# A change to a kernel

A Trainium2 kernel in Tile for eight cores. Each change is traced through the code before it is run; then its result is given, and at the end why.

## The inputs

From the reference program:

~~~python
kernel_name = 'mk_macaron_d2_jaxref_r8_10a10f'
~~~

The reference program's inputs, by name, type and shape, before any split over the cores:

~~~text
L0_attn_x: bfloat16 [8, 256, 128]
L0_attn_gamma: bfloat16 [128]
L0_attn_beta: bfloat16 [128]
L0_attn_W_in: bfloat16 [128, 256]
L0_attn_conv_w: bfloat16 [3, 1, 128]
L0_attn_conv_b: bfloat16 [128]
L0_attn_W_xp: bfloat16 [128, 64]
L0_attn_W_Bg: bfloat16 [128, 16]
L0_attn_W_Cg: bfloat16 [128, 16]
L0_attn_W_dt: bfloat16 [64, 128]
L0_attn_b_dt: bfloat16 [128]
L0_attn_W_Bp: bfloat16 [16, 128]
L0_attn_W_Cp: bfloat16 [16, 128]
L0_attn_A: bfloat16 [128]
L0_attn_D_skip: bfloat16 [128]
L0_attn_W_out: bfloat16 [128, 128]
L0_ffn_Wr1: bfloat16 [128, 32]
L0_ffn_br1: bfloat16 [32]
L0_ffn_Wr2: bfloat16 [32, 8]
L0_ffn_br2: bfloat16 [8]
L0_ffn_Ws1: bfloat16 [128, 512]
L0_ffn_bs1: bfloat16 [512]
L0_ffn_Ws2: bfloat16 [512, 128]
L0_ffn_bs2: bfloat16 [128]
L0_ffn_We1: bfloat16 [8, 128, 512]
L0_ffn_be1: bfloat16 [8, 512]
L0_ffn_We2: bfloat16 [8, 512, 128]
L0_ffn_be2: bfloat16 [8, 128]
L1_attn_splat_positions: bfloat16 [64, 128]
L1_attn_splat_log_scales: bfloat16 [64]
L1_attn_splat_amplitudes: bfloat16 [64]
L1_attn_Wv: bfloat16 [128, 128]
L1_attn_Wo: bfloat16 [128, 128]
L1_ffn_W_r: bfloat16 [128, 128]
L1_ffn_W_k: bfloat16 [128, 128]
L1_ffn_W_v: bfloat16 [128, 128]
L1_ffn_mu_r: bfloat16 [128]
L1_ffn_mu_k: bfloat16 [128]
~~~

## The kernel

This version passes the check below.

~~~python
import math
import concourse.bass as bass
import concourse.tile as tile
from concourse import mybir
F32 = mybir.dt.float32
BF16 = mybir.dt.bfloat16
F16 = mybir.dt.float16
U32 = mybir.dt.uint32
ALU = mybir.AluOpType
ACT = mybir.ActivationFunctionType
AX = mybir.AxisListType
E = mybir.EngineType
LNEXP = "natural_log_exp_and_others"
SILU = "silu_and_others"
def input_shard_spec():
    return {"L0_attn_x": (("core_a", "core_b", "hbm"), None, None)}
def kernel(tc, ins, outs):
    nc = tc.nc
    V, S, G, T, SP = nc.vector, nc.scalar, nc.gpsimd, nc.tensor, nc.sync
    with (
        tc.tile_pool(name="sb", bufs=1) as sb,
        tc.tile_pool(name="hp", bufs=5) as hp,
        tc.tile_pool(name="wk", bufs=2) as wk,
        tc.tile_pool(name="ps", bufs=1, space=bass.MemoryType.PSUM) as ps,
        tc.manual_schedule(engines={E.Activation, E.SP, E.DVE, E.PE, E.Pool}),
    ):
        def st(shape, dt, name):
            return sb.tile(shape, dt, name=name)
        def big():
            return ps.tile([128, 4, 256], F32, name="psA", tag="A", bufs=2)
        def mid(shape=(128, 2, 256), dt=F32):
            return ps.tile(list(shape), dt, name="psB", tag="B", bufs=2)
        def pst(tag, shape, dt=F32):
            return ps.tile(shape, dt, name="ps" + tag, tag=tag, bufs=2)
        def row(n):
            return ins[n].rearrange("(o i) -> o i", o=1)
        xb = st([128, 2, 128], BF16, "xb")
        SP.dma_start(out=xb[:], in_=ins["L0_attn_x"][0].rearrange("(p j) d -> p j d", j=2))
        S.preload_act_table_set(LNEXP)
        vecs = st([8, 128], BF16, "vecs")
        vnames = ("L0_attn_gamma", "L0_attn_beta", "L0_attn_conv_b", "L0_attn_b_dt", "L0_attn_A", "L0_attn_D_skip",
                  "L1_ffn_mu_r", "L1_ffn_mu_k")
        w1raw = st([128, 9, 512], BF16, "w1raw")
        w2 = st([128, 9, 512], BF16, "w2")
        bc = st([128, 9, 512], BF16, "bc")
        wr1 = st([128, 32], BF16, "wr1")
        wr1bc = st([128, 32], BF16, "wr1bc")
        def load_w1(a, b):
            src = ins["L0_ffn_Ws1"].rearrange("(o d) i -> d o i", o=1) if a == 8 else \
                ins["L0_ffn_We1"][a:b].rearrange("e d i -> d e i")
            SP.dma_start(out=w1raw[:, a:b, :], in_=src)
        def load_w2(a, b):
            src = ins["L0_ffn_Ws2"].rearrange("(p c) n -> p (c n)", c=4) if a == 8 else \
                ins["L0_ffn_We2"][a:b].rearrange("e (p c) n -> p e (c n)", c=4)
            SP.dma_start(out=w2[:, 8, :] if a == 8 else w2[:, a:b, :], in_=src)
        def load_bc(a, b):
            if a == 8:
                SP.dma_start(out=bc[:, 8, :], in_=ins["L0_ffn_Ws1"][127:128, :].partition_broadcast(128))
                return
            SP.dma_start(out=bc[:, a:b, :],
                         in_=ins["L0_ffn_We1"][a:b, 127:128, :].rearrange("e o i -> (o e) i").partition_broadcast(128))
        NB = 2
        load_w1(0, 1)
        load_w1(1, 3)
        SP.dma_start(out=wr1[:], in_=ins["L0_ffn_Wr1"][:, :])
        SP.dma_start(out=wr1bc[:], in_=ins["L0_ffn_Wr1"][127:128, :].partition_broadcast(128))
        load_bc(2, 4)
        load_w1(3, 4)
        load_w2(0, 2)
        load_w1(4, 6)
        load_bc(4, 6)
        load_w2(2, 4)
        load_w1(6, 8)
        load_bc(6, 8)
        load_w2(4, 6)
        load_w1(8, 9)
        load_bc(8, 9)
        load_w2(6, 8)
        load_w2(8, 9)
        w_in = st([128, 256], BF16, "w_in")
        SP.dma_start(out=w_in[:], in_=ins["L0_attn_W_in"][:, :])
        cwb = st([128, 3, 128], BF16, "cwb")
        SP.dma_start(out=cwb[:], in_=ins["L0_attn_conv_w"].rearrange("k o d -> (o k) d").partition_broadcast(128))
        w_out = st([128, 128], BF16, "w_out")
        SP.dma_start(out=w_out[:], in_=ins["L0_attn_W_out"][:, :])
        for i in (0, 1, 2, 3, 6, 7):
            SP.dma_start(out=vecs[i:i + 1, :], in_=row(vnames[i]))
        lw = st([128, 5, 128], BF16, "lw")
        lnames = ("L1_ffn_W_r", "L1_ffn_W_k", "L1_ffn_W_v", "L1_attn_Wv", "L1_attn_Wo")
        for i in range(4):
            SP.dma_start(out=lw[:, i, :], in_=ins[lnames[i]][:, :])
        spl = st([64, 128], BF16, "spl")
        SP.dma_start(out=spl[:], in_=ins["L1_attn_splat_positions"][:, :])
        SP.dma_start(out=lw[:, 4, :], in_=ins[lnames[4]][:, :])
        load_bc(0, 2)
        wz = st([128, 512], BF16, "wz")
        V.memset(wz[:], 0.0)
        w1z = st([128, 512], F16, "w1z")
        V.memset(w1z[:], 0.0)
        def warm(n):
            p = mid((128, 512))
            for _ in range(n):
                T.matmul(p[:], wz[:, 0:128], wz[:], start=True, stop=True)
        warm(8)
        eps1 = st([128, 2], F32, "eps1")
        V.memset(eps1[:, 0:1], 1e-5)
        V.memset(eps1[:, 1:2], 1e-10)
        xnT_F = [st([128, 256], F16, f"xnTF{i}") for i in range(2)]
        rh = [st([128, 256], F32, f"rh{i}") for i in range(2)]
        wgs = [st([128, 2, 128], F32, f"wg{i}") for i in range(2)]
        wgTs = [st([128, 2, 128], F16, f"wgT{i}") for i in range(2)]
        wr1d = st([128, 128], F16, "wr1d")
        wr2 = st([128, 8], F32, "wr2")
        V.memset(wr1d[:], 0.0)
        V.memset(wr2[:], 0.0)
        def zero_pad(eng, i):
            eng.memset(rh[i][:], 0.0)
            eng.memset(rh[i][32:33, :], 1.0)
            eng.memset(xnT_F[i][96:128, :], 1.0)
            eng.memset(wgs[i][:], 0.0)
            eng.memset(wgs[i][:, :, 8:9], 0.5)
        zero_pad(V, 0)
        iota = st([128, 2, 8], F32, "iota")
        for e in range(8):
            V.memset(iota[:, :, e:e + 1], float(e))
        def eye(dt, name):
            t = st([128, 128], dt, name)
            G.memset(t[:], 0.0)
            G.affine_select(out=t[:], in_=t[:], compare_op=ALU.not_equal, fill=1.0, base=0,
                            pattern=[[-1, 128]], channel_multiplier=1)
            return t
        idh = eye(F16, "idh")
        b1c = st([128, 4], F32, "b1c")
        G.dma_start(out=b1c[:], in_=ins["L0_ffn_be1"][0].rearrange("(p c) -> p c", c=4))
        G.dma_start(out=w1z[127:128, :], in_=ins["L0_ffn_be1"][1:2, :])
        G.dma_start(out=wr1d[127:128, 0:32], in_=row("L0_ffn_br1"))
        G.dma_start(out=wr2[0:32, :], in_=ins["L0_ffn_Wr2"][:, :])
        G.dma_start(out=wr2[32:33, :], in_=row("L0_ffn_br2"))
        w1 = st([128, 9, 512], F16, "w1")
        G.dma_start(out=w1[127:128, 0:8, :], in_=ins["L0_ffn_be1"].rearrange("(o e) i -> o e i", o=1))
        G.dma_start(out=w1[127:128, 8, :], in_=row("L0_ffn_bs1"))
        idf = eye(F32, "idf")
        wcat = st([128, 112], BF16, "wcat")
        G.dma_start(out=wcat[:, 0:64], in_=ins["L0_attn_W_xp"][:, :])
        G.dma_start(out=wcat[:, 64:80], in_=ins["L0_attn_W_Bg"][:, :])
        G.dma_start(out=wcat[:, 96:112], in_=ins["L0_attn_W_Cg"][:, :])
        wup = st([112, 128], BF16, "wup")
        G.dma_start(out=wup[0:64, :], in_=ins["L0_attn_W_dt"][:, :])
        G.dma_start(out=wup[64:80, :], in_=ins["L0_attn_W_Bp"][:, :])
        G.dma_start(out=wup[96:112, :], in_=ins["L0_attn_W_Cp"][:, :])
        b2 = st([9, 128], F16, "b2")
        G.dma_start(out=b2[0:8, :], in_=ins["L0_ffn_be2"][:, :])
        G.dma_start(out=b2[8:9, :], in_=row("L0_ffn_bs2"))
        b2d = st([128, 128], F16, "b2d")
        G.memset(b2d[:], 0.0)
        G.memset(wgTs[0][:], 0.0)
        G.tensor_tensor(w1[0:127, 8, :], w1raw[0:127, 8, :], bc[0:127, 8, :], ALU.subtract)
        G.tensor_scalar(b2d[0:9, :], b2[:], 2.0, None, ALU.mult)
        idb = st([128, 128], BF16, "idb")
        G.tensor_copy(idb[:], idf[:])
        for i in (4, 5):
            G.dma_start(out=vecs[i:i + 1, :], in_=row(vnames[i]))
        winf = st([128, 128], F32, "winf")
        wconv = st([128, 3, 128], F32, "wconv")
        for k in range(3):
            G.tensor_tensor(wconv[:, k, :], w_in[:, 0:128], cwb[:, k, :], ALU.mult)
        G.tensor_copy(winf[:], w_in[:, 128:256])
        woutf = st([128, 128], F32, "woutf")
        G.tensor_copy(woutf[:], w_out[:])
        xT = st([128, 258], F32, "AxT")
        G.memset(xT[:, 0:1], 0.0)
        G.memset(xT[:, 257:258], 0.0)
        la = st([64, 2], F32, "la")
        for i, n in enumerate(("L1_attn_splat_log_scales", "L1_attn_splat_amplitudes")):
            G.dma_start(out=la[:, i:i + 1], in_=ins[n].rearrange("(p o) -> p o", o=1))
        ones = st([128, 128], F32, "ones")
        G.memset(ones[:], 1.0)
        onesh = st([128, 64], F16, "onesh")
        G.memset(onesh[:], 1.0)
        G.memset(wgTs[1][:], 0.0)
        zero_pad(G, 1)
        ge = st([128, 2, 128], BF16, "ge")
        G.memset(ge[:], 0.0)
        a2 = st([128, 1], F32, "a2")
        G.memset(a2[:], 0.0)
        cm = {}
        for n in "KL":
            cm[n] = st([128, 257], F16, n + "xh")
            G.memset(cm[n][:, 0:1], 0.0)
        Kxt = st([128, 257], F32, "Kxt")
        G.memset(Kxt[:, 0:1], 0.0)
        v1 = st([128, 2, 129], BF16, "v1")
        G.memset(v1[:, :, 128:129], 1.0)
        def pair(shape, dt, name):
            return [st(shape, dt, f"{name}{j}") for j in range(2)]
        def stats(x, name):
            mv = pair([128, 2], F32, name + "mv")
            bs = [wk.tile([128, 6], F32, name="bs", tag="bs") for _ in range(2)]
            for j in range(2):
                V.bn_stats(bs[j][:], x[:, j, :])
            for j in range(2):
                V.bn_aggr(mv[j][:], bs[j][:])
            return mv
        def rstd_of(mv, name, a=1.0, which=0):
            l, r = pair([128, 1], F32, name + "ln"), pair([128, 1], F32, name + "rs")
            for j in range(2):
                S.activation(l[j][:], mv[j][:, 1:2], ACT.Ln, bias=eps1[:, which:which + 1], scale=a)
            for j in range(2):
                S.activation(r[j][:], l[j][:], ACT.Exp, scale=-0.5)
            return r, l
        def normalize(x, mv, r, dt, name):
            xn = pair([128, 128], dt, name + "xn")
            for j in range(2):
                V.tensor_scalar(xn[j][:], x[:, j, :], mv[j][:, 0:1], r[j][:], ALU.subtract, ALU.mult)
            return xn
        def transpose2(xn, dt, tag="B"):
            p = [pst(tag, [128, 128], dt) for _ in range(2)]
            for j in range(2):
                T.transpose(p[j][:], xn[j][:], (idh if dt == F16 else idf)[:])
            return p
        def tview(ap):
            return ap.rearrange("q (p j) -> q j p", j=2)
        def derive_w1(e):
            V.tensor_tensor(w1[0:127, e, :], w1raw[0:127, e, :], bc[0:127, e, :], ALU.subtract)
        def moe(x, idx, first, steps, fill, prep=None):
            nm = f"F{idx}"
            mv = stats(x, nm)
            r, _ = rstd_of(mv, nm)
            S.preload_act_table_set(SILU)
            fill()
            xn = normalize(x, mv, r, F16, nm)
            if first:
                V.tensor_tensor(wr1d[0:127, 0:32], wr1[0:127, :], wr1bc[0:127, :], ALU.subtract)
            p = transpose2(xn, F16)
            xnT = xnT_F[idx]
            if first:
                xnP = st([128, 256], F16, nm + "xnP")
                for j in range(2):
                    V.tensor_copy(xnP[:, j * 128:(j + 1) * 128], p[j][:])
            for j in range(2):
                V.tensor_copy(xnT[0:127, j * 128:(j + 1) * 128], p[j][0:127])
            pr = mid((128, 256))
            lg = st([128, 2, 8], F32, nm + "lg")
            m8 = st([128, 2, 8], F32, nm + "m8")
            i8 = st([128, 2, 8], U32, nm + "i8")
            dd = st([128, 2, 8], F32, nm + "dd")
            ex = st([128, 2, 8], F32, nm + "ex")
            dn = st([128, 2, 8], F32, nm + "dn")
            sm = st([128, 2], F32, nm + "sm")
            q = st([128, 2], F32, nm + "q")
            sel = st([128, 2, 2, 8], F32, nm + "sel")
            sel2 = st([128, 2, 2, 8], F32, nm + "sel2")
            wg = wgs[idx]
            def router1():
                T.matmul(pr[:], wr1d[:], xnT[:], start=True, stop=True)
                if first:
                    V.tensor_scalar(rh[idx][0:32, :], pr[0:32, :], 0.0, None, ALU.max)
                else:
                    S.activation(rh[idx][0:32, :], pr[0:32, :], ACT.Relu)
            def router2():
                pl = mid((128, 2, 8))
                for j in range(2):
                    T.matmul(pl[:, j, :], rh[idx][:, j * 128:(j + 1) * 128], wr2[:], start=True, stop=True)
                V.tensor_copy(lg[:], pl[:])
                for j in range(2):
                    V.max(m8[:, j, :], lg[:, j, :])
                V.tensor_tensor(dd[:], m8[:], m8[:, :, 0:1].broadcast_to([128, 2, 8]), ALU.subtract)
            def tanh1():
                S.activation(ex[:], dd[:], ACT.Tanh, scale=0.5)
            def gates():
                i8f = st([128, 2, 2], F32, nm + "i8f")
                for j in range(2):
                    V.max_index(i8[:, j, :], m8[:, j, :], lg[:, j, :])
                V.tensor_scalar(dn[:], ex[:], -1.0, 1.0, ALU.mult, ALU.add)
                V.tensor_copy(i8f[:], i8[:, :, 0:2])
                V.reciprocal(dn[:], dn[:])
                V.tensor_tensor(sel[:, 0, :, :], iota[:], i8f[:, :, 0:1].broadcast_to([128, 2, 8]), ALU.is_equal)
                V.scalar_tensor_tensor(ex[:], ex[:], 1.0, dn[:], ALU.add, ALU.mult)
                V.tensor_tensor(sel[:, 1, :, :], iota[:], i8f[:, :, 1:2].broadcast_to([128, 2, 8]), ALU.is_equal)
                V.reduce_sum(sm[:], ex[:], axis=AX.X)
                V.tensor_tensor(sel2[:, 0, :, :], sel[:, 0, :, :], sel[:, 1, :, :], ALU.add)
                V.reciprocal(sm[:], sm[:])
                V.tensor_tensor(sel2[:, 1, :, :], sel[:, 0, :, :], sel[:, 1, :, :], ALU.subtract)
                V.scalar_tensor_tensor(q[:], ex[:, :, 1], 1.0, sm[:], ALU.subtract, ALU.mult)
                V.tensor_scalar(sel2[:], sel2[:], 0.25, None, ALU.mult)
            def gates_final():
                S.activation(q[:], q[:], ACT.Tanh, scale=-0.25)
                for j in range(2):
                    V.scalar_tensor_tensor(wg[:, j, 0:8], sel2[:, 1, j, :], q[:, j:j + 1], sel2[:, 0, j, :],
                                           ALU.mult, ALU.add)
            acc = st([128, 2, 128], F32, nm + "acc")
            wgT = wgTs[idx]
            hh, pas = {}, {}
            def layer1(e):
                raw = first and e < NB
                w, xs = (w1raw, xnP) if raw else (w1, xnT)
                if raw and e == 0:
                    pa = pas[e] = [t[:, i, :] for t in [pst("Y", [128, 2, 256]) for _ in range(2)] for i in range(2)]
                else:
                    pas[e] = big()
                    pa = [pas[e][:, c, :] for c in range(4)]
                for c in range(4) if raw and e == 0 else (0, 2, 1, 3):
                    lw_ = w[:, e, :].rearrange("q (p c) -> q c p", c=4)[:, c, :]
                    T.matmul(pa[c], lw_, xs[:], start=True, stop=not (raw and e == 1))
                    if raw and e == 1 and c in (2, 3):
                        for b in (c - 2, c):
                            T.matmul(pa[b], w1z.rearrange("q (p c) -> q c p", c=4)[:, b, :], xnT[:],
                                     start=False, stop=True)
            def silu(e):
                pa = pas[e]
                h = hh[e] = hp.tile([128, 4, 256], F16, name="h", tag="h")
                if first and e == 0:
                    for c in range(4):
                        S.activation(h[:, c, :], pa[c], ACT.Silu, bias=b1c[:, c:c + 1])
                elif e == 8:
                    for j in range(2):
                        S.activation(h[:, :, j * 128:(j + 1) * 128], pa[:, :, j * 128:(j + 1) * 128], ACT.Silu)
                else:
                    S.activation(h[:], pa[:], ACT.Silu)
            pys = {}
            def layer2(e):
                h = hh[e]
                if e == 8:
                    py = [pst(t, [128, 128])[:] for t in "YB"]
                else:
                    pt = pst("YYBB"[e % 4], [128, 2, 128])
                    py = [pt[:, j, :] for j in range(2)]
                pys[e] = py
                for j in range(2):
                    if e == 8:
                        T.matmul(py[j], wgT[:, j, :], b2d[:], start=True, stop=False)
                    for c in range(4):
                        T.matmul(py[j], h[:, c, j * 128:(j + 1) * 128], w2[:, e, c * 128:(c + 1) * 128],
                                 start=(c == 0 and e < 8), stop=(c == 3))
            def accum(e):
                for j in range(2):
                    V.scalar_tensor_tensor(acc[:, j, :], pys[e][j], 0.5 if e == 8 else wg[:, j, e:e + 1],
                                           (x if e == 0 else acc)[:, j, :], ALU.mult, ALU.add)
            def gates_t():
                pw = mid((128, 2, 128))
                for j in range(2):
                    T.transpose(pw[:, j, :], wg[:, j, :], idf[:])
                S.copy(wgT[0:9], pw[0:9])
            for step in steps.split():
                k, a = step.rstrip("0123456789"), step[len(step.rstrip("0123456789")):]
                a = [int(a)] if a else []
                {"L": layer1, "S": silu,
                 "M": layer2, "A": accum, "D": derive_w1, "Ra": router1, "Rb": router2, "Ta": tanh1,
                 "G": gates, "Tb": gates_final, "Wt": gates_t, "P": prep}[k](*a)
            S.preload_act_table_set(LNEXP)
            return acc
        wcatT = st([112, 128], BF16, "wcatT")
        wdbc = st([128, 3, 128], F32, "wdbc")
        PT = []
        def prep_transposes():
            PT.append(pst("A", [128, 136], BF16))
            pt = PT[0]
            T.transpose(pt[0:80, 0:128], wcat[:, 0:80], idb[:])
            T.transpose(pt[96:112, 0:128], wcat[:, 96:112], idb[:])
            T.transpose(pt[:, 128:136], vecs[0:8, :], idb[0:8, 0:8])
        x1 = moe(xb, 0, True, """
            L0 S0 D2 Ra L1 S1 D3 Rb Ta D4 L2 S2 G M0 L3 S3 D5 Tb M1 L4 S4 D6 A0 M2 L5 S5 A1 M3 L6 D7 A2 S6
            M4 L7 A3 S7 Wt M5 L8 A4 S8 A5 M6 A6 M7 A7 M8 A8 P""", lambda: None, prep_transposes)
        vt = st([128, 8], F32, "vt")
        gamma, beta, convb, bdt, Acol, Dcol, mur, muk = [vt[:, i:i + 1] for i in range(8)]
        lwT = st([128, 4, 128], BF16, "lwT")
        mu1 = st([128, 2], F32, "mu1")
        qc = st([64, 1], F32, "qc")
        pm2 = st([128, 64], F16, "pm2")
        pT = st([128, 64], F32, "pT")
        pT2 = st([128, 64], F32, "pT2")
        wvo = st([128, 128], F16, "wvo")
        qd = st([64, 64], F32, "qd")
        qb = st([128, 64], F32, "qb")
        wr_f = st([128, 2, 128], F32, "wr_f")
        wr_h = st([128, 2, 128], F16, "wr_h")
        wk_h = st([128, 2, 128], F16, "wk_h")
        wv_q = st([128, 128], BF16, "wv_q")
        pt = PT[0]
        S.copy(wcatT[0:80, :], pt[0:80, 0:128])
        S.copy(wcatT[96:112, :], pt[96:112, 0:128])
        S.copy(vt[:], pt[:, 128:136])
        mv = stats(x1, "A")
        r2, _ = rstd_of(mv, "A2", 1.0 + 1e-5, 1)
        pt2 = pst("A", [128, 640], BF16)
        for i in range(4):
            T.transpose(pt2[:, i * 128:128 + i * 128], lw[:, i, :], idb[:])
        T.transpose(pt2[:, 512:576], spl[:], idb[0:64, 0:64])
        warm(1)
        for i, (a, b) in enumerate(((0, 64), (64, 80), (96, 112))):
            pm = pst("BBY"[i], [128, 128])
            T.matmul(pm[:], wcatT[a:b, :], wup[a:b, :], start=True, stop=True)
            if i < 2:
                V.tensor_copy(wdbc[:, i, :], pm[:])
        warm(3)
        r, _ = rstd_of(mv, "A")
        S.activation(qc[:], la[:, 0:1], ACT.Exp, scale=-2.0)
        S.preload_act_table_set(SILU)
        xn = normalize(x1, mv, r2, F32, "A")
        V.tensor_copy(wdbc[:, 2, :], pm[:])
        p = transpose2(xn, F32)
        warm(2)
        xTv = tview(xT[:, 1:257])
        for j in range(2):
            V.tensor_scalar(xTv[:, j, :], p[j][:], gamma, beta, ALU.mult, ALU.add)
        H = [slice(0, 128), slice(128, 256)]
        pz = pst("Y", [128, 256])
        T.matmul(pz[:], winf[:], xT[:, 1:257], start=True, stop=True)
        px = [pst("A", [128, 128]), pst("Y", [128, 128])]
        for h in range(2):
            for k in range(3):
                T.matmul(px[h][:], wconv[:, k, :], xT[:, h * 128 + k:h * 128 + k + 128], start=(k == 0), stop=(k == 2))
        S.copy(lwT[:], pt2[:, 0:512].rearrange("q (i f) -> q i f", i=4))
        sz = st([128, 256], F32, "sz")
        S.activation(sz[:], pz[:], ACT.Silu)
        xa = [st([128, 128], F32, f"xa{h}") for h in range(2)]
        for h in range(2):
            S.activation(xa[h][:], px[h][:], ACT.Silu, bias=convb)
        S.preload_act_table_set(LNEXP)
        xg = st([128, 256], F32, "xg")
        for h in range(2):
            G.tensor_scalar(xg[:, H[h]], xa[h][:], Dcol, None, ALU.mult)
            G.tensor_tensor(xg[:, H[h]], xg[:, H[h]], sz[:, H[h]], ALU.mult)
        base = st([128, 2, 128], F32, "Abase")
        nm_, r1 = pair([128, 1], F32, "Anm"), pair([128, 1], F32, "Ar1")
        for j in range(2):
            V.scalar_tensor_tensor(nm_[j][:], mv[j][:, 0:1], -1.0, r[j][:], ALU.mult, ALU.mult)
            V.tensor_scalar(r1[j][:], r[j][:], 1.0, None, ALU.add)
        V.tensor_scalar(pm2[:], pt2[:, 512:576], -2.0, None, ALU.mult)
        V.tensor_copy(pT[:], pt2[:, 512:576])
        for j in range(2):
            V.tensor_scalar(base[:, j, :], x1[:, j, :], r1[j][:], nm_[j][:], ALU.mult, ALU.add)
        V.tensor_scalar(qc[:], qc[:], -0.5, None, ALU.mult)
        V.tensor_scalar(mu1[:], vt[:, 6:8], -1.0, 1.0, ALU.mult, ALU.add)
        V.tensor_scalar(qd[:], idf[0:64, 0:64], qc[:], None, ALU.mult)
        V.tensor_tensor(a2[0:64, :], la[:, 1:2], la[:, 1:2], ALU.mult)
        G.tensor_scalar(wr_f[:, 0, :], lwT[:, 0, :], mur, None, ALU.mult)
        G.tensor_scalar(wr_f[:, 1, :], lwT[:, 0, :], mu1[:, 0:1], None, ALU.mult)
        G.tensor_copy(wr_h[:], wr_f[:])
        G.tensor_scalar(wk_h[:, 0, :], lwT[:, 1, :], muk, None, ALU.mult)
        G.tensor_scalar(wk_h[:, 1, :], lwT[:, 1, :], mu1[:, 1:2], None, ALU.mult)
        G.tensor_scalar(wv_q[:], lwT[:, 2, :], 0.25, None, ALU.mult)
        G.tensor_tensor(pT2[:], pT[:], pT[:], ALU.mult)
        G.tensor_scalar(pT2[:], pT2[:], 1.0, None, ALU.add)
        def proj(i, tags):
            o = [pst(t, [128, 128]) for t in tags]
            for h in range(2):
                T.matmul(o[h][:], wdbc[:, i, :], xa[h][:], start=True, stop=True)
            return o
        def halves(n):
            return [st([128, 128], F32, f"{n}{h}") for h in range(2)]
        pdt = proj(0, "BB")
        pB = proj(1, "AA")
        pC = proj(2, "YY")
        ab, dl, dA, u, cs = [halves(n) for n in ("ab", "dl", "dA", "u", "cs")]
        hs = st([128, 256], F32, "hs")
        for h in range(2):
            V.tensor_scalar(ab[h][:], pdt[h][:], bdt, 40.0, ALU.add, ALU.min)
        for h in range(2):
            S.activation(ab[h][:], ab[h][:], ACT.Exp)
            S.activation(ab[h][:], ab[h][:], ACT.Ln, bias=1.0)
        for h in range(2):
            V.tensor_tensor(u[h][:], pB[h][:], xa[h][:], ALU.mult)
        for h in range(2):
            V.tensor_tensor(cs[h][:], pC[h][:], sz[:, H[h]], ALU.mult)
            V.scalar_tensor_tensor(dl[h][:], pdt[h][:], bdt, ab[h][:], ALU.add, ALU.max)
            S.activation(dA[h][:], dl[h][:], ACT.Exp, scale=Acol)
            if h == 0:
                V.tensor_tensor(u[0][:], u[0][:], dl[0][:], ALU.mult)
        pmv = pst("B", [128, 256])
        T.matmul(pmv[:, 0:64], ones[0:64, :], qd[:], start=True, stop=True)
        T.matmul(pmv[:, 128:256], lwT[:, 3, :], lw[:, 4, :], start=True, stop=True)
        po = [pst(t, [128, 128]) for t in "AA"]
        for j in range(2):
            T.matmul(po[j][:], tview(xg[:])[:, j, :], woutf[:], start=True, stop=False)
        S.copy(wvo[:], pmv[:, 128:256])
        S.copy(qb[:], pmv[:, 0:64])
        hg = st([128, 256], F32, "hg")
        V.tensor_tensor_scan(hs[:, H[0]], dA[0][:], u[0][:], 0.0, ALU.mult, ALU.add)
        V.tensor_tensor(u[1][:], u[1][:], dl[1][:], ALU.mult)
        V.tensor_tensor_scan(hs[:, H[1]], dA[1][:], u[1][:], hs[:, 127:128], ALU.mult, ALU.add)
        for h in range(2):
            V.tensor_tensor(hg[:, H[h]], hs[:, H[h]], cs[h][:], ALU.mult)
        for j in range(2):
            T.matmul(po[j][:], tview(hg[:])[:, j, :], woutf[:], start=False, stop=True)
        x2 = st([128, 2, 128], F32, "x2")
        for j in range(2):
            V.tensor_tensor(x2[:, j, :], base[:, j, :], po[j][:], ALU.add)
        warm(7)
        def fill2():
            for e in range(NB):
                derive_w1(e)
        x3 = moe(x2, 1, False, """
            Ra L0 S0 Rb L1 Ta S1 G L2 S2 M0 Tb L3 S3 M1 A0 L4 S4 M2 A1 L5 S5 M3 A2 L6 S6 M4 A3 Wt L7 S7 M5 A4 L8 S8
            M6 A5 M7 A6 A7 M8 A8""", fill2)
        def cmix(x, nm, fine, out_dt):
            mv = stats(x, nm)
            r, _ = rstd_of(mv, nm)
            if not fine:
                S.preload_act_table_set(SILU)
            warm(6 if fine else 4)
            dt = F32 if fine else F16
            xn = normalize(x, mv, r, dt, nm)
            xh = cm[nm]
            xt, wr = (Kxt, wr_f) if fine else (xh, wr_h)
            for j in range(2):
                for tag, dst, ev in (("B", xh, V.tensor_copy), ("Y", xt, S.copy))[:2 if fine else 1]:
                    p = pst(tag, [128, 128], dt)
                    T.transpose(p[:], xn[j][:], (idf if fine else idh)[:])
                    ev(tview(dst[:, 1:257])[:, j, :], p[:])
            if fine:
                S.preload_act_table_set(SILU)
            pk = pst("A", [128, 256])
            T.matmul(pk[:], wk_h[:, 0, :], xh[:, 1:257], start=True, stop=False)
            T.matmul(pk[:], wk_h[:, 1, :], xh[:, 0:256], start=False, stop=True)
            rk = st([128, 256], F16, nm + "rk")
            V.tensor_scalar(rk[:], pk[:], 0.0, None, ALU.max)
            ka = st([128, 256], F16, nm + "ka")
            V.tensor_tensor(ka[:], rk[:], rk[:], ALU.mult)
            th = pair([128, 128], F32, nm + "th")
            for j in range(2):
                pr = pst("AY"[j], [128, 128])
                T.matmul(pr[:], tview(xt[:, 1:257])[:, j, :], wr[:, 0, :], start=True, stop=False)
                T.matmul(pr[:], tview(xt[:, 0:256])[:, j, :], wr[:, 1, :], start=False, stop=True)
                S.activation(th[j][:], pr[:], ACT.Tanh, scale=0.5)
            if fine:
                S.preload_act_table_set(LNEXP)
            y = st([128, 2, 128], out_dt, nm + "y")
            pv = [pst("B", [128, 128]) for _ in range(2)]
            for j in range(2):
                T.matmul(pv[j][:], tview(ka[:])[:, j, :], wv_q[:], start=True, stop=True)
            for j in range(2):
                V.scalar_tensor_tensor(th[j][:], th[j][:], 1.0, pv[j][:], ALU.add, ALU.mult)
            for j in range(2):
                V.tensor_tensor(y[:, j, :], th[j][:], x[:, j, :], ALU.add)
            return y
        x4 = cmix(x3, "K", True, F32)
        pg = [pst("A", [128, 64]) for _ in range(2)]
        for j in range(2):
            T.matmul(pg[j][:], ones[:], pT2[:], start=True, stop=False)
        warm(6)
        mv = stats(x4, "Gs")
        r, l = rstd_of(mv, "Gs")
        xn = normalize(x4, mv, r, F16, "Gs")
        x2n = pair([128, 1], F32, "x2n")
        dg = pair([128, 128], F16, "dg")
        for j in range(2):
            S.activation(x2n[j][:], l[j][:], ACT.Exp, scale=-1.0)
        for j in range(2):
            V.tensor_scalar(dg[j][:], idh[:], x2n[j][:], -128.0 * 1e-5, ALU.mult, ALU.mult)
        p = transpose2(xn, F16)
        xh = st([128, 256], F16, "Gxh")
        for j in range(2):
            V.tensor_copy(xh[:, j * 128:(j + 1) * 128], p[j][:])
        for j in range(2):
            T.matmul(pg[j][:], dg[j][:], onesh[:], start=False, stop=False)
        for j in range(2):
            T.matmul(pg[j][:], xh[:, j * 128:(j + 1) * 128], pm2[:], start=False, stop=True)
        pvv = pst("B", [128, 2, 128])
        for j in range(2):
            T.matmul(pvv[:, j, :], xh[:, j * 128:(j + 1) * 128], wvo[:], start=True, stop=True)
        ga = st([128, 2, 64], F32, "ga")
        for j in range(2):
            V.scalar_tensor_tensor(ga[:, j, :], pg[j][:], 0.0, qb[:], ALU.max, ALU.mult)
        S.activation(ge[:, :, 0:64], ga[:], ACT.Exp)
        V.tensor_copy(v1[:, :, 0:128], pvv[:])
        pgT = [pst("Y", [128, 128], BF16) for _ in range(2)]
        geT = pair([128, 128], BF16, "geT")
        for j in range(2):
            T.transpose(pgT[j][:], ge[:, j, :], idb[:])
        for j in range(2):
            S.copy(geT[j][:], pgT[j][:])
        pM = pst("B", [128, 129])
        for j in range(2):
            T.matmul(pM[:], ge[:, j, :], v1[:, j, :], start=(j == 0), stop=(j == 1))
        Mb = st([128, 129], BF16, "Mb")
        V.tensor_scalar(Mb[:], pM[:], a2[:], None, ALU.mult)
        pO = pst("A", [128, 2, 129])
        for j in range(2):
            T.matmul(pO[:, j, :], geT[j][:], Mb[:], start=True, stop=True)
        warm(3)
        rd = st([128, 2], F32, "rd")
        V.tensor_scalar(rd[:], pO[:, :, 128], 1e-8, None, ALU.add)
        V.reciprocal(rd[:], rd[:])
        x5 = st([128, 2, 128], F32, "x5")
        for j in range(2):
            V.scalar_tensor_tensor(x5[:, j, :], pO[:, j, 0:128], rd[:, j:j + 1], x4[:, j, :], ALU.mult, ALU.add)
        y = cmix(x5, "L", False, BF16)
        every = st([128, 8, 256], BF16, "every")
        yf = y[:].rearrange("p j d -> p (j d)")
        out = outs[0].rearrange("r (p j) d -> p r (j d)", j=2)
        cuts = [slice(i * 32, i * 32 + 32) for i in range(4)]
        with tc.collective(replica_groups=[list(range(8))], shared_outs=[every[:]], sems=4) as cc:
            for q, sem in zip(cuts, cc.sems):
                cc.remote_dma_broadcast_einops(every[q], yf[q], remote_sem=sem, repeat="R p f -> S p R f")
            for q, sem in zip(cuts, cc.sems):
                cc.wait_inc(sem, 16, acquire=[every[q]])
        for q, eng in zip(cuts, (SP, SP, SP, SP)):
            eng.dma_start(out=out[q], in_=every[q])
~~~

## The check

Each version is built for the chip and then run in the instruction-level simulator with its race detector on. The run must end, and the outputs must be finite and agree with the reference within bounds. A version can fail by a data race, a semaphore race, a deadlock, NaN or inf, wrong values, a read of memory that it has not written, or a refusal by the build. The simulator fills memory that was never written with NaN and refuses most reads of bytes that still belong to an earlier tile. Tile gives a tile its slot at its first write; tiles of one tag take their slots in the order in which the code first writes them, while other ready work may be reordered; a deadlock over slots is found when the kernel is built. The race detector takes semaphore waits and drains, with what follows from them, as order. Queue order serves between TensorE's matmuls and transposes, except in the row-tile case below; on another engine it does not order a compute instruction's write after an earlier compute instruction's read, whatever the distance. It also counts as data races, when nothing orders them, two engines on one PSUM bank and 32-partition quadrant, reads included; two matmuls from different row tiles of one tiling mode into one bank and quadrant; and two Pool instructions in which different Q7 cores both read or both write the same 16 partitions, the cores being counted from each operand's start partition. A wait on an engine's compute instruction covers its earlier compute instructions. Most reads of SBUF or PSUM bytes last written under another tensor's name are refused, padding included.

## Change 1, to the kernel above

~~~diff
--- before.py
+++ after.py
@@ -141,13 +141,15 @@
         G.dma_start(out=w1[127:128, 8, :], in_=row("L0_ffn_bs1"))
         idf = eye(F32, "idf")
         wcat = st([128, 112], BF16, "wcat")
+        G.memset(wcat[:, 80:96], 0.0)
+        wup = st([112, 3, 128], BF16, "wup")
+        G.memset(wup[:], 0.0)
         G.dma_start(out=wcat[:, 0:64], in_=ins["L0_attn_W_xp"][:, :])
         G.dma_start(out=wcat[:, 64:80], in_=ins["L0_attn_W_Bg"][:, :])
         G.dma_start(out=wcat[:, 96:112], in_=ins["L0_attn_W_Cg"][:, :])
-        wup = st([112, 128], BF16, "wup")
-        G.dma_start(out=wup[0:64, :], in_=ins["L0_attn_W_dt"][:, :])
-        G.dma_start(out=wup[64:80, :], in_=ins["L0_attn_W_Bp"][:, :])
-        G.dma_start(out=wup[96:112, :], in_=ins["L0_attn_W_Cp"][:, :])
+        G.dma_start(out=wup[0:64, 0, :], in_=ins["L0_attn_W_dt"][:, :])
+        G.dma_start(out=wup[64:80, 1, :], in_=ins["L0_attn_W_Bp"][:, :])
+        G.dma_start(out=wup[96:112, 2, :], in_=ins["L0_attn_W_Cp"][:, :])
         b2 = st([9, 128], F16, "b2")
         G.dma_start(out=b2[0:8, :], in_=ins["L0_ffn_be2"][:, :])
         G.dma_start(out=b2[8:9, :], in_=row("L0_ffn_bs2"))
@@ -160,13 +162,15 @@
         G.tensor_copy(idb[:], idf[:])
         for i in (4, 5):
             G.dma_start(out=vecs[i:i + 1, :], in_=row(vnames[i]))
-        winf = st([128, 128], F32, "winf")
+        winf = st([128, 128], F16, "winf")
         wconv = st([128, 3, 128], F32, "wconv")
         for k in range(3):
             G.tensor_tensor(wconv[:, k, :], w_in[:, 0:128], cwb[:, k, :], ALU.mult)
         G.tensor_copy(winf[:], w_in[:, 128:256])
         woutf = st([128, 128], F32, "woutf")
         G.tensor_copy(woutf[:], w_out[:])
+        wouth = st([128, 128], F16, "wouth")
+        G.tensor_copy(wouth[:], w_out[:])
         xT = st([128, 258], F32, "AxT")
         G.memset(xT[:, 0:1], 0.0)
         G.memset(xT[:, 257:258], 0.0)
@@ -355,8 +359,7 @@
         def prep_transposes():
             PT.append(pst("A", [128, 136], BF16))
             pt = PT[0]
-            T.transpose(pt[0:80, 0:128], wcat[:, 0:80], idb[:])
-            T.transpose(pt[96:112, 0:128], wcat[:, 96:112], idb[:])
+            T.transpose(pt[0:112, 0:128], wcat[:], idb[:])
             T.transpose(pt[:, 128:136], vecs[0:8, :], idb[0:8, 0:8])
         x1 = moe(xb, 0, True, """
             L0 S0 D2 Ra L1 S1 D3 Rb Ta D4 L2 S2 G M0 L3 S3 D5 Tb M1 L4 S4 D6 A0 M2 L5 S5 A1 M3 L6 D7 A2 S6
@@ -377,45 +380,42 @@
         wk_h = st([128, 2, 128], F16, "wk_h")
         wv_q = st([128, 128], BF16, "wv_q")
         pt = PT[0]
-        S.copy(wcatT[0:80, :], pt[0:80, 0:128])
-        S.copy(wcatT[96:112, :], pt[96:112, 0:128])
+        S.copy(wcatT[:], pt[0:112, 0:128])
         S.copy(vt[:], pt[:, 128:136])
         mv = stats(x1, "A")
         r2, _ = rstd_of(mv, "A2", 1.0 + 1e-5, 1)
         pt2 = pst("A", [128, 640], BF16)
         for i in range(4):
             T.transpose(pt2[:, i * 128:128 + i * 128], lw[:, i, :], idb[:])
-        T.transpose(pt2[:, 512:576], spl[:], idb[0:64, 0:64])
-        warm(1)
-        for i, (a, b) in enumerate(((0, 64), (64, 80), (96, 112))):
-            pm = pst("BBY"[i], [128, 128])
-            T.matmul(pm[:], wcatT[a:b, :], wup[a:b, :], start=True, stop=True)
-            if i < 2:
-                V.tensor_copy(wdbc[:, i, :], pm[:])
+        pm = pst("Y", [128, 3, 128])
+        T.matmul(pm[:], wcatT[:], wup[:], start=True, stop=True)
         warm(3)
         r, _ = rstd_of(mv, "A")
         S.activation(qc[:], la[:, 0:1], ACT.Exp, scale=-2.0)
         S.preload_act_table_set(SILU)
         xn = normalize(x1, mv, r2, F32, "A")
-        V.tensor_copy(wdbc[:, 2, :], pm[:])
         p = transpose2(xn, F32)
+        T.transpose(pt2[:, 512:576], spl[:], idb[0:64, 0:64])
         warm(2)
         xTv = tview(xT[:, 1:257])
         for j in range(2):
             V.tensor_scalar(xTv[:, j, :], p[j][:], gamma, beta, ALU.mult, ALU.add)
+        V.tensor_copy(wdbc[:], pm[:])
+        xTh = st([128, 256], F16, "xTh")
+        G.tensor_copy(xTh[:], xT[:, 1:257])
         H = [slice(0, 128), slice(128, 256)]
-        pz = pst("Y", [128, 256])
-        T.matmul(pz[:], winf[:], xT[:, 1:257], start=True, stop=True)
         px = [pst("A", [128, 128]), pst("Y", [128, 128])]
         for h in range(2):
             for k in range(3):
                 T.matmul(px[h][:], wconv[:, k, :], xT[:, h * 128 + k:h * 128 + k + 128], start=(k == 0), stop=(k == 2))
+        pz = pst("Y", [128, 256])
+        T.matmul(pz[:], winf[:], xTh[:], start=True, stop=True)
         S.copy(lwT[:], pt2[:, 0:512].rearrange("q (i f) -> q i f", i=4))
         sz = st([128, 256], F32, "sz")
+        xa = [st([128, 128], F32, f"xa{h}") for h in range(2)]
+        for h in range(2):
+            S.activation(xa[h][:], px[h][:], ACT.Silu, bias=convb)
         S.activation(sz[:], pz[:], ACT.Silu)
-        xa = [st([128, 128], F32, f"xa{h}") for h in range(2)]
-        for h in range(2):
-            S.activation(xa[h][:], px[h][:], ACT.Silu, bias=convb)
         S.preload_act_table_set(LNEXP)
         xg = st([128, 256], F32, "xg")
         for h in range(2):
@@ -452,21 +452,22 @@
         pdt = proj(0, "BB")
         pB = proj(1, "AA")
         pC = proj(2, "YY")
-        ab, dl, dA, u, cs = [halves(n) for n in ("ab", "dl", "dA", "u", "cs")]
+        ab, vv, dl, dA, u, cs = [halves(n) for n in ("ab", "vv", "dl", "dA", "u", "cs")]
         hs = st([128, 256], F32, "hs")
         for h in range(2):
-            V.tensor_scalar(ab[h][:], pdt[h][:], bdt, 40.0, ALU.add, ALU.min)
-        for h in range(2):
-            S.activation(ab[h][:], ab[h][:], ACT.Exp)
+            S.activation(ab[h][:], pdt[h][:], ACT.Exp, bias=bdt)
+        for h in range(2):
             S.activation(ab[h][:], ab[h][:], ACT.Ln, bias=1.0)
         for h in range(2):
             V.tensor_tensor(u[h][:], pB[h][:], xa[h][:], ALU.mult)
         for h in range(2):
             V.tensor_tensor(cs[h][:], pC[h][:], sz[:, H[h]], ALU.mult)
-            V.scalar_tensor_tensor(dl[h][:], pdt[h][:], bdt, ab[h][:], ALU.add, ALU.max)
+        for h in range(2):
+            V.tensor_scalar(vv[h][:], pdt[h][:], bdt, None, ALU.add)
+        for h in range(2):
+            V.scalar_tensor_tensor(dl[h][:], ab[h][:], 31.0, vv[h][:], ALU.min, ALU.max)
             S.activation(dA[h][:], dl[h][:], ACT.Exp, scale=Acol)
-            if h == 0:
-                V.tensor_tensor(u[0][:], u[0][:], dl[0][:], ALU.mult)
+            V.tensor_tensor(u[h][:], u[h][:], dl[h][:], ALU.mult)
         pmv = pst("B", [128, 256])
         T.matmul(pmv[:, 0:64], ones[0:64, :], qd[:], start=True, stop=True)
         T.matmul(pmv[:, 128:256], lwT[:, 3, :], lw[:, 4, :], start=True, stop=True)
@@ -475,14 +476,13 @@
             T.matmul(po[j][:], tview(xg[:])[:, j, :], woutf[:], start=True, stop=False)
         S.copy(wvo[:], pmv[:, 128:256])
         S.copy(qb[:], pmv[:, 0:64])
-        hg = st([128, 256], F32, "hg")
+        hg = st([128, 256], F16, "hg")
         V.tensor_tensor_scan(hs[:, H[0]], dA[0][:], u[0][:], 0.0, ALU.mult, ALU.add)
-        V.tensor_tensor(u[1][:], u[1][:], dl[1][:], ALU.mult)
         V.tensor_tensor_scan(hs[:, H[1]], dA[1][:], u[1][:], hs[:, 127:128], ALU.mult, ALU.add)
         for h in range(2):
             V.tensor_tensor(hg[:, H[h]], hs[:, H[h]], cs[h][:], ALU.mult)
         for j in range(2):
-            T.matmul(po[j][:], tview(hg[:])[:, j, :], woutf[:], start=False, stop=True)
+            T.matmul(po[j][:], tview(hg[:])[:, j, :], wouth[:], start=False, stop=True)
         x2 = st([128, 2, 128], F32, "x2")
         for j in range(2):
             V.tensor_tensor(x2[:, j, :], base[:, j, :], po[j][:], ALU.add)
~~~

### Trace

**Step 1. The diff, hunk by hunk.**
- Hunk 1: `wcat[:, 80:96]` gets a Pool memset. `wup` grows from [112, 128] to [112, 3, 128], is zeroed, and receives its three weight blocks at middle indices 0, 1, 2.
- Hunk 2: `winf` becomes F16, and a new F16 tile `wouth` is copied from `w_out`.
- Hunk 3: two transposes into `pt` become one, over 112 columns.
- Hunk 4: one `S.copy` fills `wcatT`. Three small matmuls (tags B, B, Y) become one 384-column matmul into a Y tile. The `spl` transpose moves after `transpose2`, and `warm(1)` goes. `wdbc` is evacuated once, after `xTv`. New `xTh` (F16) is written by Pool. `pz` moves after `px`, and the SiLU order is swapped.
- Hunk 5: new pair `vv`. Exp reads `pdt` directly with bias `bdt`, the clamp moves to `min 31`, and the `u` multiply runs for both halves in the loop.
- Hunk 6: `hg` becomes F16 and multiplies `wouth`; the separate `u[1]` multiply is removed.

**Step 2. Is every byte of the widened operands written?**
`wcat` columns 0:64, 64:80 and 96:112 come from DMAs, and 80:96 from `G.memset(wcat[:, 80:96], 0.0)`. That covers all 112 columns on 128 partitions.
`wup` is zeroed entirely before the DMAs to [0:64, 0], [64:80, 1] and [96:112, 2]. The memset and DMAs overlap, so an order is needed; both name the same tile, and Tile derives that write-after-write wait from its access history.
`T.transpose(pt[0:112, 0:128], wcat[:], idb[:])` writes 112 rows, and `S.copy(wcatT[:], pt[0:112, 0:128])` reads those same rows. No unwritten byte is read.

**Step 3. Does the fused matmul compute the same thing?**
For block i, `pm[:, i, :]` sums over 112 rows of `wcatT` times `wup[:, i, :]`. At i=0 only rows 0:64 are nonzero, at i=1 only 64:80, at i=2 only 96:112. Rows 80:96 are zero on both sides, so no NaN enters through 0 × garbage.
The size is 3 × 128 = 384 fp32 columns, 1536 bytes, under one 2 KiB bank and under 512 moving columns. Both operands are BF16 with K=112 starting at partition 0. The output and moving operand each have two free dims of equal shape; later dims are plain element steps along a partition. The result equals the three old products.

**Step 4. PSUM slots and order on Y.**
Slots: A is 2 × 4 KiB, B and Y 2 × 2 KiB, which is 4+2+2 = 8 banks. `pm` does not enlarge Y, whose largest tile is already [128, 2, 256].
First writes on Y run: `py` of M8, `pm`, `px[1]`, `pz`, then `pC[0]`, `pC[1]`. `pm` takes the slot of expert 5, freed by A5. `px[1]` takes M8's slot, freed by A8. `pz` needs `pm` free, which means `V.tensor_copy(wdbc[:], pm[:])`. On VectorE that copy stands after the two `xTv` writes, which need only `p` and `vt`; neither needs `pz`.
`pC[0]` needs `px[1]` free (SiLU of `xa[1]`) and `pC[1]` needs `pz` free (SiLU of `sz`). Both stand on ScalarE ahead of anything that awaits `pC`. No cycle.

**Step 5. Tags A and B.**
On A: `PT[0]`, `pt2`, `px[0]`, `pB` ×2, `po` ×2. `px[0]` waits for the copies to `wcatT` and `vt`, which stand early on ScalarE. `pB` waits for `pt2`'s readers `lwT`, `pm2`, `pT`, and for `px[0]`'s SiLU; all precede users of `pB`.
On B: `warm(3)`, `p[0]`, `p[1]`, `warm(2)`, `pdt` ×2, `pmv`. `warm(2)` waits for `xTv` with j=0, which needs no later TensorE work. `pmv` now waits for Exp and `vv` to have read `pdt[0]`. Before `vv`, VectorE does `u` (from `pB`) and `cs` (from `pC`), all written before `pmv` in TensorE's order. It closes.

**Step 6. Does the moved `spl` transpose collide?**
It writes `pt2[:, 512:576]`, bytes 1024 to 1152 of the same bank. Its readers `pm2` and `pT` come later in the code, as does `S.copy(lwT[:], ...)`. The transpose rewrites no other columns, and clearing bits leaves the data of 0:512 intact. The output starts at byte 1024 and its count of 64 is even, so the pairs are aligned.

**Step 7. Two engines now read `pdt`: a bank conflict?**
`S.activation(ab[h][:], pdt[h][:], ACT.Exp, bias=bdt)` and `V.tensor_scalar(vv[h][:], pdt[h][:], bdt, None, ALU.add)` read one bank. The Trainium skill counts a ScalarE read against a VectorE read as a collision. Both accesses name one tile, and Tile serialises any same-bank pair of two engines within a tensor, reads included. That orders them. `pdt[0]` and `pdt[1]` are different tiles on different banks.

**Step 8. The softplus rewrite.**
With v = pdt + bdt: for small v, `ab` = ln(1+exp v), which exceeds v, so the max gives `ab`. For v at 35, ln gives about 35, min gives 31, and max(31, 35) = 35, correct. At v exactly 31 the two agree to rounding.
Is an inf possible? Exp overflows above about 88, where the old code clamped at 40. Then `min` would restore 31 and max v, though inf would have appeared on the way. `xa` is SiLU of a normalised stream through projections; 88 would be far out. The drawing of weights is not printed, so this stays a small residual.
Operands: `ab` and `vv` are SBUF, 31.0 an immediate. Exp and Ln share the LNEXP set.

**Step 9. F16 paths.**
`winf` and `wouth` hold BF16 weights, exact in F16 outside the subnormals. `xTh` is rounded to 11 bits, as is `hg`. Both matmuls have F16 on both sides. The `po` group opens with F32 operands and closes with F16; PSUM accumulates in fp32, and the opener sets the bits, so `start=False` adds.
`hg` could overflow only past 65504; for negative `Acol` the scan decays. Errors near 2^-11 reach x2, and the second router already rounds its input to F16, so a near-tie flip is possible but not much likelier.

**Step 10. Pool and the removed lines.**
`G.tensor_copy(xTh[:], xT[:, 1:257])` follows both `xTv` writes and starts at partition 0 on both sides, so each core keeps its 16 partitions. The new memsets start at partition 0 too. `u[1]` is multiplied once, in the loop, before its scan. SBUF growth is about 1.5 KiB.

**Step 11. Weighing.**
No certain fault was found. Ranked remainders are precision from F16 `hg`/`xTh`, then an unclamped Exp. The riskiest new access is the double read of `pdt`, closed by Tile's same-bank serialisation of the tile that both lines name. The forecast is a pass.

Verdict before the run: it passes the check (chance of passing: 85 in 100).

### Result

The version passed the check.

## Why change 1 passed

A near version failed with a data race:

~~~text
concourse.bass_interp.WorkerRaceCondition: Worker process crashed during simulation: 1 (exit code 1), 2 (exit code 1), 3 (exit code 1), 4 (exit code 1), 5 (exit code 1), 6 (exit code 1), 7 (exit code 1), 8 (exit code 1)
[cut]
~~~

From that version to this one:

~~~diff
--- before.py
+++ after.py
@@ -142,11 +142,13 @@
         idf = eye(F32, "idf")
         wcat = st([128, 112], BF16, "wcat")
+        G.memset(wcat[:, 80:96], 0.0)
+        wup = st([112, 3, 128], BF16, "wup")
+        G.memset(wup[:], 0.0)
         G.dma_start(out=wcat[:, 0:64], in_=ins["L0_attn_W_xp"][:, :])
         G.dma_start(out=wcat[:, 64:80], in_=ins["L0_attn_W_Bg"][:, :])
         G.dma_start(out=wcat[:, 96:112], in_=ins["L0_attn_W_Cg"][:, :])
-        wup = st([112, 128], BF16, "wup")
-        G.dma_start(out=wup[0:64, :], in_=ins["L0_attn_W_dt"][:, :])
-        G.dma_start(out=wup[64:80, :], in_=ins["L0_attn_W_Bp"][:, :])
-        G.dma_start(out=wup[96:112, :], in_=ins["L0_attn_W_Cp"][:, :])
+        G.dma_start(out=wup[0:64, 0, :], in_=ins["L0_attn_W_dt"][:, :])
+        G.dma_start(out=wup[64:80, 1, :], in_=ins["L0_attn_W_Bp"][:, :])
+        G.dma_start(out=wup[96:112, 2, :], in_=ins["L0_attn_W_Cp"][:, :])
         b2 = st([9, 128], F16, "b2")
         G.dma_start(out=b2[0:8, :], in_=ins["L0_ffn_be2"][:, :])
@@ -358,6 +360,5 @@
             PT.append(pst("A", [128, 136], BF16))
             pt = PT[0]
-            T.transpose(pt[0:80, 0:128], wcat[:, 0:80], idb[:])
-            T.transpose(pt[96:112, 0:128], wcat[:, 96:112], idb[:])
+            T.transpose(pt[0:112, 0:128], wcat[:], idb[:])
             T.transpose(pt[:, 128:136], vecs[0:8, :], idb[0:8, 0:8])
         x1 = moe(xb, 0, True, """
@@ -380,6 +381,5 @@
         wv_q = st([128, 128], BF16, "wv_q")
         pt = PT[0]
-        S.copy(wcatT[0:80, :], pt[0:80, 0:128])
-        S.copy(wcatT[96:112, :], pt[96:112, 0:128])
+        S.copy(wcatT[:], pt[0:112, 0:128])
         S.copy(vt[:], pt[:, 128:136])
         mv = stats(x1, "A")
@@ -389,6 +389,5 @@
             T.transpose(pt2[:, i * 128:128 + i * 128], lw[:, i, :], idb[:])
         pm = pst("Y", [128, 3, 128])
-        for i, (a, b) in enumerate(((0, 64), (64, 80), (96, 112))):
-            T.matmul(pm[:, i, :], wcatT[a:b, :], wup[a:b, :], start=True, stop=True)
+        T.matmul(pm[:], wcatT[:], wup[:], start=True, stop=True)
         warm(3)
         r, _ = rstd_of(mv, "A")
~~~

The easiest place to break is the projection-weight product, where three results now share one PSUM tile, `pm = pst("Y", [128, 3, 128])`: 1536 bytes, one bank. The near version filled that tile with `T.matmul(pm[:, i, :], wcatT[a:b, :], wup[a:b, :], ...)` for rows 0:64, 64:80 and 96:112. Those operands start at partitions 0, 64 and 96, so they are different row tiles, and every output spans all 128 partitions.

The check's rule decides: two matmuls from different row tiles of one tiling mode into one bank and quadrant are a data race, and queue order does not serve across row tiles. The message as printed, which is cut, names no pair; of the three, the two 16-row products at 64 and 96 are the likeliest to share a tiling mode.

The passing version issues `T.matmul(pm[:], wcatT[:], wup[:], ...)`, a single instruction starting at row 0, so no second row tile exists. Its sum is right because `G.memset(wup[:], 0.0)` zeroes the off-block rows, and `G.memset(wcat[:, 80:96], 0.0)`, with the single transpose and copy, gives rows 80:96 defined zeros.

The kernel before the change had the same three row slices, protected by `pst("BBY"[i], ...)`: three tiles in separate banks. On trn2 the PSUM page of the Trainium skill reports such writes raising the collision error or silently wrong sums; the near version on a chip is not run.

The trace in hindsight. Step 3 comes nearest to the deciding fact with "K=112 starting at partition 0", but uses it for size and layout and never asks about row tiles, so the risk that the near version exposes is closed only by implication. Step 2 closes the unwritten gap in columns 80:96. Recounts agree: 384 columns, 1536 bytes, 8 banks, the Y and B slot orders, and 1.5 KiB of SBUF growth.

The result settles, for the simulator's inputs, the doubts of steps 8 and 9: the Exp without its clamp and the F16 rounding. Step 8 says openly that the drawing of the weights is not printed, and its bound on `pdt` is a guess.

To carry over. When several small matmuls are merged into one PSUM tile, check the start partition of each one's operands: slices at different row tiles of one tiling mode that write one bank and quadrant are a data race when nothing orders them; a wait or an explicit drain between them, separate banks, or one matmul over all rows with the off-block rows zeroed and every row written each cure it.
